# A change to a kernel

A Trainium2 kernel in raw Bass. Each change is traced through the code before it is run; then its result is given, and at the end why.

## The inputs

From the reference program:

~~~python
kernel_name = 'mk_seq_postln_d1_jaxref_r8_d7ed37'
~~~

The reference program's inputs, by name, type and shape:

~~~text
L0_attn_x: float32 [4, 1024, 128]
L0_attn_W_in: float32 [128, 416]
L0_attn_conv_k: float32 [4, 1, 160]
L0_attn_theta: float32 [1, 1, 32, 4, 8]
L0_attn_decay_slopes: float32 [28]
L0_attn_anchor_slopes: float32 [4]
L0_attn_score_scale: float32 [32]
L0_attn_W_re: float32 [4, 4]
L0_attn_W_im: float32 [4, 4]
L0_attn_norm_scale: float32 [8]
L0_attn_W_out: float32 [128, 128]
L0_ffn_router_w: float32 [8, 128]
L0_ffn_w_fc: float32 [8, 512, 128]
L0_ffn_w_proj: float32 [8, 128, 512]
L0_ffn_shared_fc: float32 [512, 128]
L0_ffn_shared_proj: float32 [128, 512]
~~~

## The kernel

This version passes the check below. Parts that the changes do not touch are left out, as marked.

~~~python
from contextlib import ExitStack
import concourse.bass as bass
from concourse import mybir
ALU = mybir.AluOpType
ACT = mybir.ActivationFunctionType
AX = mybir.AxisListType
F32 = mybir.dt.float32
F32R = mybir.dt.float32r
I32 = mybir.dt.int32
U32 = mybir.dt.uint32
P = 128
D = 128
B, L = 4, 1024
TPB = L // P
NT = B * TPB
K, H, M, KQ = 32, 4, 8, 4
REP = K // KQ
KH = K * H
# ... lines 19 to 21 left out
HALO = TAPS - 1
E, FF = 8, 512
FC = FF // P
NE = E + 1
GT = 4
NG = NT // GT
NTOK = B * L
NINV = 2
ROWS = 256
# ... lines 31 to 36 left out
def build(nc, x, W_in, conv_k, theta, decay_slopes, anchor_slopes, score_scale, W_re, W_im,
          norm_scale, W_out, router_w, w_fc, w_proj, shared_fc, shared_proj, tables, out):
    ctx = ExitStack()
    def sb(name, shape, dt=F32, c=ctx):
        return c.enter_context(nc.sbuf_tensor(name, shape, dt))
    def ps(name, shape, c):
        return c.enter_context(nc.psum_tensor(name, shape, F32))
    with ctx:
        x_tok = sb("x_tok", [P, NT + 1, D])
        xT = sb("xT", [P, 2, B, HALO + L + P], F32R)
        y_all = sb("y_all", [P, NT, KH])
        p_tok = sb("p_tok", [P, TPB, B, K])
        inv_den = sb("inv_den", [P, TPB, B, K])
        ident = sb("ident", [P, P])
        tri = sb("tri", [P, P])
# ... lines 52 to 54 left out
        w_out = sb("w_out", [P, D])
        routerT = sb("routerT", [P, E])
        half_pi = sb("half_pi", [P, 1])
        rows = sb("rows", [P, P + NT])
        x1_dram = nc.dram_tensor("x1_scratch", (NTOK, D), F32, kind="Internal").ap()
        pick_dram = nc.dram_tensor("pick_scratch", (2 * NTOK, D), F32, kind="Internal").ap()
        setup(nc, x, W_in, conv_k, theta, decay_slopes, anchor_slopes, score_scale, W_re, W_im,
# ... lines 62 to 68 stand in the diff
          thblk, w_out, routerT, half_pi, rows):
    with ExitStack() as c:
        def sb(name, shape, dt=F32):
            return c.enter_context(nc.sbuf_tensor("setup_" + name, shape, dt))
        def ps(name, shape):
            return c.enter_context(nc.psum_tensor("setup_" + name, shape, F32))
        def sem(name):
            return c.enter_context(nc.semaphore("setup_" + name))
# ... lines 77 to 122 left out
        x_high = sem("x_high")
        x_low = sem("x_low")
# ... lines 125 to 134 left out
        block = c.enter_context(nc.Block())
        N_SMALL = 7
        @block.sync
        def _(sp_):
            sp_.dma_start(ident[:], tables[:, 0:P]).then_inc(ident_in, 16)
            for b in range(B):
                sp_.dma_start(x_tok[:, b * TPB:(b + 1) * TPB, :],
                              x[b].rearrange("(j p) d -> p j d", p=P)).then_inc(x_in[b], 16)
            sp_.dma_start(tri[:], tables[:, P:2 * P]).then_inc(tabs_in, 16)
            sp_.dma_start(dist[:], tables[:, 2 * P:2 * P + L]).then_inc(tabs_in, 16)
            sp_.dma_start(rows[:], tables[:, 2 * P + L:]).then_inc(tabs_in, 16)
            sp_.wait_ge(tabs_in, 48)
        @block.scalar
        def _(act):
            act.dma_start(w_in[:], W_in).then_inc(w_arrived, 16)
            with nc.allow_non_contiguous_dma(reason="small parameter rows"):
# ... lines 151 to 162 left out
                act.dma_start(w_out[:], W_out).then_inc(small_in, 16)
                act.dma_start(r_w[:], router_w).then_inc(small_in, 16)
            for g in range(2 * B):
                act.wait_ge(x_turned, g + 1)
                b, half = g // 2, g % 2
                nc.scalar.copy(xT[:, 0, b, HALO + half * 512:HALO + (half + 1) * 512], pst[g % 2][:]
                               ).then_inc(x_high, 1)
# ... lines 170 to 177 left out
            nc.scalar.copy(wconv[:, 0], wconv_f[:]).then_inc(made_high, 1)
            act.wait_ge(made, 2)
            nc.scalar.copy(thblk[:, 0], th_f[:]).then_inc(made_high, 1)
# ... lines 181 to 183 left out
            nc.scalar.copy(p_tok[:].rearrange("p j b k -> p (j b k)"), pp[:]).then_inc(p_kept, 1)
            act.wait_ge(made, 3)
            nc.scalar.copy(wq[:, 0], wq_f[:].rearrange("p i q m -> p (i q m)")).then_inc(made_high, 1)
        @block.gpsimd
        def _(pool):
# ... lines 189 to 216 left out
            nc.gpsimd.tensor_tensor(wq_f[:, 1], wq_f[:, 1], wq_t[:, 1], ALU.subtract).then_inc(made, 1)
# ... lines 218 to 224 left out
        def _(pe):
            pe.wait_ge(ident_in, 16)
            def turn(g):
# ... lines 228 to 230 left out
                if g >= 2:
                    pe.wait_ge(x_low, g - 1)
# ... lines 233 to 236 left out
            def scores(b):
                pe.wait_ge(x_low, 2 * b + 2)
# ... lines 239 to 258 left out
            nc.tensor.transpose(pt[:, 0:E], r_w[:], ident[0:E, 0:E]).then_inc(r_turned, 1)
# ... lines 260 to 274 left out
        def _(dve):
# ... lines 276 to 292 left out
            nc.vector.tensor_tensor(ws[:, 1], ws_f[:], ws[:, 0].bitcast(F32), ALU.subtract).then_inc(folded, 1)
# ... lines 294 to 296 left out
            def low(g):
                b, half = g // 2, g % 2
                dve.wait_ge(x_high, g + 1)
                hi = xT[:, 0, b, HALO + half * 512:HALO + (half + 1) * 512]
                nc.vector.tensor_tensor(xT[:, 1, b, HALO + half * 512:HALO + (half + 1) * 512],
                                        pst[g % 2][:], hi.bitcast(F32), ALU.subtract).then_inc(x_low, 1)
# ... lines 303 to 353 left out
            for j in range(1, TPB - 1):
                dve.wait_ge(cum_done, j)
                nc.vector.tensor_tensor(cum[:, j], cum[:, j - 1], pt_v[:, j], ALU.add).then_inc(cum_done, 1)
# ... lines 357 to 361 left out
def memory(nc, xT, y_all, p_tok, inv_den, tri, wconv, wq, thblk, half_pi):
    with ExitStack() as c:
        def sb(name, shape, dt=F32):
            return c.enter_context(nc.sbuf_tensor("memory_" + name, shape, dt))
        def ps(name, shape):
            return c.enter_context(nc.psum_tensor("memory_" + name, shape, F32))
        def sem(name):
            return c.enter_context(nc.semaphore("memory_" + name))
# ... lines 370 to 406 left out
        block = c.enter_context(nc.Block())
# ... lines 408 to 416 left out
        def _(pe):
# ... lines 418 to 465 left out
            def body(step, first, last):
                for b in range(B):
                    if not (last and b + 3 >= B):
                        phases(*ahead(step, b, 3))
                    if not last:
                        values(*ahead(step, b, 4))
                    sums(step, b, first, last)
            steps(pe, front, body)
        @block.scalar
        def _(act):
            def k_part(step, b, lead=False):
# ... lines 477 to 480 left out
                nc.scalar.copy(k_st[:, s, 0, :], pk[:]).then_inc(k_high, 1)
            def rounding(step, b, lead=False):
# ... lines 483 to 490 left out
                nc.scalar.copy(query[:, b, :], pq[:]).then_inc(q_kept, 1)
# ... lines 492 to 503 left out
            def rows(step, b, h, first):
# ... lines 505 to 537 left out
        def _(dve):
# ... lines 539 to 549 left out
            def fraction(step, b, lead=False):
# ... lines 551 to 554 left out
                nc.vector.scalar_tensor_tensor(frac[:, s, :], rounded[:, s, :], -ROUND, ph[:],
                                               ALU.add, ALU.subtract).then_inc(frac_done, 1)
# ... lines 557 to 587 left out
            def body(step, first, last):
                if not first:
                    dve.wait_ge(inverted, 1)
                for b in range(B):
                    if not (last and b + 3 >= B):
                        fraction(*ahead(step, b, 3))
                    if not last:
                        x_part(*ahead(step, b, 4))
                        k_part(*ahead(step, b, 4))
                    read_out(step, b, first)
            steps(dve, front, body)
        @block.gpsimd
        def _(pool):
            def weigh(step, b, lead, first):
# ... lines 602 to 611 left out
                if not first:
                    pool.wait_ge(wfeat_done, i + 1)
                    pool.wait_ge(rows_kept, 2 * (i - B) + 2)
                    nc.gpsimd.sem_inc(carry_due, 1)
                    pool.dma_start(wfeat[0:1, s].rearrange("p h c -> p (h c)"),
                                   last_rows[P - 1:P, b, :], accum_op=ALU.add).then_inc(carried[b], 16)
            for b in range(B):
                weigh(0, b, b < 2, True)
# ... lines 620 to 626 stand in the diff
        w2 = ctx.enter_context(nc.sbuf_tensor("w2", [P, NE, FC, D], F32))
        logits = ctx.enter_context(nc.sbuf_tensor("logits", [P, NT, E], F32))
        weight = ctx.enter_context(nc.sbuf_tensor("weight", [P, 2, NT], F32))
# ... lines 630 to 641 stand in the diff
            return c.enter_context(nc.sbuf_tensor("project_" + name, shape, dt))
        def ps(name, shape):
            return c.enter_context(nc.psum_tensor("project_" + name, shape, F32))
        def sem(name):
            return c.enter_context(nc.semaphore("project_" + name))
        w_nat = sb("w_nat", [P, 2, 2, FC, D])
        sy = sb("sy", [P, GT * KH])
        syT = sb("syT", [P, GT, P])
        res = sb("res", [P, GT, D])
        stats = sb("stats", [P, GT, 6])
        mv = sb("mv", [P, GT, 2])
        std = sb("std", [P, GT])
        rstd = sb("rstd", [P, GT])
# ... lines 655 to 669 stand in the diff
        w_low = sem("w_low")
        silu_done = sem("silu_done")
        sy_ready = sem("sy_ready")
# ... lines 673 to 679 left out
        rstd_done = sem("rstd_done")
        xn_done = sem("xn_done")
        xnT_done = sem("xnT_done")
# ... lines 683 to 696 stand in the diff
            front()
            body(0, 0, 2)
            body(1, 1, 2)
            with eng.Fori(2, NG - 3, 2) as g:
                body(g, 0, 2)
                body(g + 1, 1, 2)
            body(NG - 2, 0, 1)
            body(NG - 1, 1, 0)
        @block.sync
        def _(sp):
# ... lines 707 to 712 left out
            def body(g, s, left):
                if left:
                    sp.wait_ge(turned, 2 * g + 2)
                    load(g + 2, 1 - s, w_fc[bass.ds(g + 1, 1), :, :].rearrange("o f d -> (o f) d"),
                         w_proj[bass.ds(g + 1, 1), :, :].rearrange("o d f -> (o d) f"))
                sp.wait_ge(xn_done, g + 1)
                sp.dma_start(x1_dram[bass.ds(g * (GT * P), GT * P), :].rearrange("(t p) d -> p t d", p=P), xn[:, s]
                             ).then_inc(stored[s], 16)
# ... lines 721 to 724 left out
        def _(pe):
# ... lines 726 to 736 left out
            def turn_y(g):
                pe.wait_ge(sy_ready, g + 1)
                if not (isinstance(g, int) and g == 0):
                    pe.wait_ge(res_done, g)
                for t in range(GT):
                    last = nc.tensor.transpose(pa[:, t * P:(t + 1) * P], sy[:, t * KH:(t + 1) * KH], ident[:])
                last.then_inc(yT_done, 1)
            def proj(g):
                pe.wait_ge(yT_kept, g + 1)
                for t in range(GT):
                    last = nc.tensor.matmul(pa[:, t * D:(t + 1) * D], syT[:, t, :], w_out[:], start=True, stop=True)
# ... lines 748 to 753 stand in the diff
            def route_x(g):
                pe.wait_ge(xnT_kept, g + 1)
                if not (isinstance(g, int) and g == 0):
                    pe.wait_ge(log_kept, g)
# ... lines 758 to 782 stand in the diff
                proj(0)
                turn_y(1)
                turn_x(0, 0)
# ... lines 786 to 793 stand in the diff
                    turn_x(g + 1, 1 - s)
                turn(g + 1, s, 16 * (g - s) + 32 + 32 * s)
                if left > 1:
# ... lines 797 to 803 stand in the diff
            def keep(n, e):
                act.wait_ge(turned, 2 * n + 1)
                nc.scalar.copy(w1[:, 0, bass.ds(e, 1), :].rearrange("p o f -> p (o f)"), pw[0][:]).then_inc(w_kept, 1)
                act.wait_ge(turned, 2 * n + 2)
                nc.scalar.copy(w2[:, bass.ds(e, 1)].rearrange("p o c d -> p (o c d)"), pw[1][:]).then_inc(w_kept, 1)
            def keep_y(g):
                act.wait_ge(yT_done, g + 1)
                nc.scalar.copy(syT[:].rearrange("p t c -> p (t c)"), pa[:]).then_inc(yT_kept, 1)
# ... lines 812 to 831 stand in the diff
            def front():
                silu(0)
                silu(1)
                keep_y(0)
                for n in range(2, NG):
                    silu(n)
# ... lines 838 to 865 stand in the diff
            def low(n, e):
                dve.wait_ge(w_kept, 2 * n + 1)
                nc.vector.tensor_tensor(w1[:, 1, bass.ds(e, 1), :].rearrange("p o f -> p (o f)"), pw[0][:],
                                        w1[:, 0, bass.ds(e, 1), :].rearrange("p o f -> p (o f)").bitcast(F32),
                                        ALU.subtract).then_inc(w_low, 1)
            def take_y(g, first):
                if first:
                    dve.wait_ge(silu_done, 1)
                else:
                    dve.wait_ge(silu_done, 2 if isinstance(g, int) and g == 1 else NG)
# ... lines 876 to 878 left out
            def measure(g, first):
# ... lines 880 to 890 left out
                nc.vector.sem_inc(stats_due, 1)
# ... lines 892 to 895 left out
                dve.wait_ge(std_done, g + 1)
                nc.vector.reciprocal(rstd[:], std[:]).then_inc(rstd_done, 1)
            def normalise(g, s):
# ... lines 899 to 915 stand in the diff
                nc.vector.tensor_copy(logits[:, bass.ds(g * GT, GT), :].rearrange("p t e -> p (t e)"), pl[:]
                                      ).then_inc(log_kept, 1)
            def front():
                take_y(0, True)
                take_y(1, False)
                measure(0, True)
# ... lines 922 to 928 stand in the diff
                keep_logits(0)
            def body(g, s, left):
# ... lines 931 to 937 stand in the diff
                if left:
# ... lines 939 to 947 stand in the diff
def route(nc, logits, tri, rows, weight, take, put, expert):
    TP = 8
    TURNS = 2 * NT // TP
    COLS = SLOTS + SLOTS % 2
    MOST = NTOK // ROWS
    with ExitStack() as c:
        def sb(name, shape, dt=F32):
            return c.enter_context(nc.sbuf_tensor("route_" + name, shape, dt))
        def ps(name, shape):
            return c.enter_context(nc.psum_tensor("route_" + name, shape, F32))
        def sem(name):
            return c.enter_context(nc.semaphore("route_" + name))
# ... lines 960 to 996 left out
        block = c.enter_context(nc.Block())
# ... lines 998 to 1006 left out
        def _(act):
            act.wait_ge(shifted, 1)
            nc.scalar.activation(prob[:], tmp[:], ACT.Exp).then_inc(exp_done, 1)
        @block.tensor
        def _(pe):
# ... lines 1012 to 1015 left out
            def body(n, s, first, last):
                pe.wait_ge(hotA, n + 1)
                pe.wait_ge(hotB, n + 1)
                for u in range(TP):
                    end = nc.tensor.matmul(plist[:], oneA[:, s, u, :], oneB[:, s, u, :], start=(first and u == 0),
                                           stop=(last and u == TP - 1))
                end.then_inc(listed, 1)
# ... lines 1023 to 1030 left out
        def _(pool):
            vv = val[:].rearrange("p r i -> p (r i)")
            def body(n, s, first):
                pool.wait_ge(hotH, n + 1)
                if not first:
                    pool.wait_ge(listed, n - 1)
                nc.gpsimd.tensor_tensor(oneB[:, s], oneH[:, s],
                                        vv[:, bass.ds(n * TP, TP)].unsqueeze(2).broadcast_to([P, TP, COLS]), ALU.mult
                                        ).then_inc(hotB, 1)
            pool.wait_ge(valued, 1)
            turns(pool, body)
        @block.vector
        def _(dve):
# ... lines 1044 to 1058 left out
            nc.vector.tensor_tensor(tmp[:], logits[:], over_e(mx[:, 0]), ALU.subtract).then_inc(shifted, 1)
# ... lines 1060 to 1071 left out
            nc.vector.tensor_tensor(sel[:], oh[:, 0], oh[:, 1], ALU.add).then_inc(sel_done, 1)
# ... lines 1073 to 1107 left out
            def body(n, s, first):
                if not first:
                    dve.wait_ge(listed, n - 1)
                nc.vector.tensor_tensor(oneA[:, s], iota.unsqueeze(1).broadcast_to([P, TP, P]),
                                        lv[:, bass.ds(n * TP, TP)].unsqueeze(2).broadcast_to([P, TP, P]), ALU.is_equal
                                        ).then_inc(hotA, 1)
                if not first:
                    dve.wait_ge(hotB, n - 1)
                nc.vector.tensor_tensor(oneH[:, s], iota[:, 0:COLS].unsqueeze(1).broadcast_to([P, TP, COLS]),
                                        hv[:, bass.ds(n * TP, TP)].unsqueeze(2).broadcast_to([P, TP, COLS]),
                                        ALU.is_equal).then_inc(hotH, 1)
# ... lines 1119 to 1122 left out
            link(nc.vector.tensor_tensor(sl[:, 1], sl[:, 1], sl[:, 0], ALU.max))
            link(nc.vector.tensor_scalar(sl[:, 1], sl[:, 1], -1.0, None, ALU.add))
            nc.vector.tensor_scalar(take[:, 0:SLOTS], sl[:, 1], 0.0, None, ALU.max)
            link(nc.vector.tensor_scalar(sl[:, 2], sl[:, 0], 0.0, float(NTOK), ALU.is_lt, ALU.mult))
# ... lines 1127 to 1135 stand in the diff
        def ps(name, shape):
            return c.enter_context(nc.psum_tensor("routed_" + name, shape, F32))
        def sem(name):
            return c.enter_context(nc.semaphore("routed_" + name))
        take_st = sb("take_st", [P, U, HALVES], U32)
        put_st = sb("put_st", [P, U, HALVES], U32)
        xg = sb("xg", [P, U, HALVES, D])
        xs = sb("xsr", [P, 2, 2, ROWS], F32R)
        w1c = sb("w1c", [P, U, 2, FF], F32R)
        w2c = sb("w2c", [P, U, FC, D])
# ... lines 1146 to 1154 stand in the diff
        scatter_due = sem("scatter_due")
        gathered = [sem(f"gathered{u}") for u in range(U)]
        scattered = [sem(f"scattered{u}") for u in range(U)]
        turned = sem("x_turned_r")
        x_high = sem("x_high_r")
        x_low = sem("x_low_r")
        w_ready = sem("w_ready")
        up_done = sem("up_done_r")
        rel_done = sem("rel_done_r")
# ... lines 1164 to 1180 stand in the diff
            return isinstance(t, int) and t < n
        def passes(t, u):
            return (16 * HALVES // U) * (t - u) + 16 * HALVES
        @block.gpsimd
        def _(pool):
            def gather(t, u):
                pool.wait_ge(take_ready, t + 1)
                if not early(t, U):
                    pool.wait_ge(turned, t - U + 1)
                pool.sem_inc(gather_due, 1)
                for h in range(HALVES):
                    nc.gpsimd.indirect_dma_start(
                        out=xg[:, u, h, :], out_offset=None, in_=x1_dram,
                        in_offset=bass.IndirectOffsetOnAxis(ap=take_st[:, u, h:h + 1], axis=0)
                    ).then_inc(gathered[u], 16)
# ... lines 1196 to 1202 stand in the diff
                pool.wait_ge(put_ready, t + 1)
                pool.sem_inc(scatter_due, 1)
                for h in range(HALVES):
                    nc.gpsimd.indirect_dma_start(
                        out=pick_dram, in_=ob[:, u, h, :], in_offset=None,
                        out_offset=bass.IndirectOffsetOnAxis(ap=put_st[:, u, h:h + 1], axis=0),
                        bounds_check=2 * NTOK - 1, oob_is_err=False).then_inc(scattered[u], 16)
            tiles(pool, front, body)
            for u in range(U):
                pool.wait_ge(scattered[u], 16 * HALVES * len(range(u, TILES, U)))
        @block.tensor
        def _(pe):
            def turn(t, u):
                pe.wait_ge(gathered[u], passes(t, u))
                if not early(t, 2):
                    pe.wait_ge(x_low, t - 1)
                for h in range(HALVES):
                    last = nc.tensor.transpose(px[u % 2][:, h * P:(h + 1) * P], xg[:, u, h, :], ident[:])
                last.then_inc(turned, 1)
            def up(t, u):
                s = u % 2
                pe.wait_ge(x_low, t + 1)
                pe.wait_ge(w_ready, t + 1)
                for q in range(FC):
                    if q % 2 == 0 and not early(t, 2):
                        pe.wait_ge(rel_done, 2 * (t - 2) + q // 2 + 1)
                    for m, (a, w) in enumerate(((0, 0), (1, 0), (0, 1))):
                        last = nc.tensor.matmul(ph[s][:, q * ROWS:(q + 1) * ROWS], w1c[:, u, w, q * P:(q + 1) * P],
                                                xs[:, s, a, :], start=(m == 0), stop=(m == 2))
                    if q % 2:
                        last.then_inc(up_done, 1)
            def down(t, u):
                s = u % 2
                pe.wait_ge(hid_done, 2 * t + 2)
                if not early(t, 2):
                    pe.wait_ge(kept, t - 1)
                for h in range(HALVES):
                    for q in range(FC):
                        last = nc.tensor.matmul(po[s][:, h * D:(h + 1) * D],
# ... lines 1242 to 1257 stand in the diff
            def high(t, u):
                act.wait_ge(turned, t + 1)
                if not early(t, 2):
                    act.wait_ge(up_done, 2 * (t - 2) + 2)
                nc.scalar.copy(xs[:, u % 2, 0, :], px[u % 2][:]).then_inc(x_high, 1)
            def rectified(t, u):
                s = u % 2
                for h in range(2):
                    o = h * 2 * ROWS
                    act.wait_ge(up_done, 2 * t + h + 1)
                    if not early(t, 1):
                        act.wait_ge(hid_done, 2 * t + h - 1)
                    nc.scalar.activation(rel[:, h, :], ph[s][:, o:o + 2 * ROWS], ACT.Relu).then_inc(rel_done, 1)
            def squared(t, u):
                s = u % 2
                for h in range(2):
                    o = h * 2 * ROWS
                    act.wait_ge(rel_done, 2 * t + h + 1)
# ... lines 1276 to 1293 stand in the diff
            def take_part(t, u):
                if not early(t, U):
                    dve.wait_ge(gathered[u], passes(t - U, u))
                nc.vector.tensor_copy(take_st[:, u, :], take[:, bass.ds(t * HALVES, HALVES)]).then_inc(take_ready, 1)
            def put_part(t, u):
                if not early(t, U):
                    dve.wait_ge(scattered[u], passes(t - U, u))
                nc.vector.tensor_copy(put_st[:, u, :], put[:, bass.ds(t * HALVES, HALVES)]).then_inc(put_ready, 1)
            def weights(t, u):
                e = dve.value_load(expert[0:1, bass.ds(t, 1)], min_val=0, max_val=E - 1)
                if not early(t, U):
                    dve.wait_ge(down_done, t - U + 1)
                nc.vector.tensor_copy(w1c[:, u], w1[:, :, bass.ds(e, 1), :].rearrange("p a o f -> p a (o f)").bitcast(F32))
                nc.vector.tensor_copy(w2c[:, u], w2[:, bass.ds(e, 1)].rearrange("p o c d -> p (o c) d")
                                      ).then_inc(w_ready, 1)
            def low(t, u):
# ... lines 1310 to 1316 stand in the diff
                for t in range(2):
# ... lines 1318 to 1324 stand in the diff
                    weights(t + 3, (u + 3) % U)
                if not beyond(t, 2):
                    low(t + 2, (u + 2) % U)
                dve.wait_ge(down_done, t + 1)
                if not early(t, U):
                    dve.wait_ge(scattered[u], passes(t - U, u))
# ... lines 1331 to 1336 stand in the diff
        def sb(name, shape, dt=F32):
            return c.enter_context(nc.sbuf_tensor("finish_" + name, shape, dt))
        def sem(name):
            return c.enter_context(nc.semaphore("finish_" + name))
        pick = sb("pick", [P, 2, 2, GT, D])
        one = sb("one", [P, 2, GT, D])
        two = sb("two", [P, 2, GT, D])
        res = sb("resf", [P, 2, GT, D])
# ... lines 1345 to 1365 left out
        block = c.enter_context(nc.Block())
        def groups(eng, front, body):
            front()
            body(0, 0)
            body(1, 1)
            with eng.Fori(2, NG - 3, 2) as g:
                body(g, 0)
                body(g + 1, 1)
            body(NG - 2, 0)
            body(NG - 1, 1)
        def early(g, n):
            return isinstance(g, int) and g < n
        @block.sync
        def _(sp):
# ... lines 1380 to 1387 left out
            def store(g, s):
                sp.wait_ge(xo_done, g + 1)
                sp.wait_ge(xo_part, g + 1)
                sp.dma_start(ov[bass.ds(g * GT, GT)].rearrange("j p d -> p j d"), xo[:, s]).then_inc(stored[s], 16)
# ... lines 1392 to 1403 left out
        def _(pool):
            def body(g, s):
                pool.wait_ge(picked[s], 16 * (g - s) + 32)
                if not early(g, 2):
                    pool.wait_ge(res_done, g - 1)
                wv = weight[:, 0, bass.ds(g * GT, GT)].unsqueeze(2).broadcast_to([P, GT, D])
                nc.gpsimd.tensor_tensor(one[:, s], pick[:, s, 0], wv, ALU.mult).then_inc(one_scaled, 1)
                pool.wait_ge(one_scaled, g + 1)
                nc.gpsimd.tensor_tensor(one[:, s], one[:, s], y_all[:, bass.ds(g * GT, GT), :], ALU.add
                                        ).then_inc(one_done, 1)
            groups(pool, lambda: None, body)
        @block.scalar
        def _(act):
# ... lines 1417 to 1438 left out
            def body(g, s):
                root(g, s)
                if not (isinstance(g, int) and g >= NG - 2):
                    second(g + 2, s)
                normalise(g, s)
            groups(act, front, body)
        @block.vector
        def _(dve):
            nc.vector.memset(eps[:], EPS).then_inc(eps_set, 1)
            def add(g, s):
# ... lines 1449 to 1453 left out
                nc.vector.tensor_tensor(res[:, s], one[:, s], two[:, s], ALU.add).then_inc(res_done, 1)
            def measure(g, s):
# ... lines 1456 to 1460 left out
                nc.vector.sem_inc(stats_done, 1)
# ... lines 1462 to 1464 left out
            def invert(g, s):
# ... lines 1466 to 1473 left out
                nc.vector.tensor_scalar(xo[:, s, t, :], res[:, s, t, :], mv[:, s, t, 0:1], rstd[:, s, t:t + 1],
                                        ALU.subtract, ALU.mult).then_inc(xo_part, 1)
# ... lines 1476 to 1478 left out
            def body(g, s):
                more = not (isinstance(g, int) and g == NG - 1)
                if more:
                    add(g + 1, 1 - s)
                invert(g, s)
                if more:
                    measure(g + 1, 1 - s)
# ... lines 1486 to 1510 left out
~~~

## The check

Each version is built for the chip and then run in the instruction-level simulator with its race detector on. The run must end, and the outputs must be finite and agree with the reference within bounds. A version can fail by a data race, a semaphore race, a deadlock, NaN or inf, wrong values, a read of memory that it has not written, or a refusal by the build. The simulator fills memory that was never written with NaN and refuses most reads of bytes that still belong to an earlier tile.

## Change 1, to the kernel above

~~~diff
--- before.py
+++ after.py
@@ -62,7 +62,8 @@
               norm_scale, W_out, router_w, tables, x_tok, xT, p_tok, inv_den, ident, tri, wconv, wq,
               thblk, w_out, routerT, half_pi, rows)
         memory(nc, xT, y_all, p_tok, inv_den, tri, wconv, wq, thblk, half_pi)
-        mixture(nc, x_tok, y_all, ident, tri, rows, w_out, routerT, w_fc, w_proj, shared_fc, shared_proj,
+        x1T = xT[:].rearrange("p a b l -> p a (b l)")[:, :, 0:NTOK]
+        mixture(nc, x_tok, x1T, y_all, ident, tri, rows, w_out, routerT, w_fc, w_proj, shared_fc, shared_proj,
                 x1_dram, pick_dram, out)
 def setup(nc, x, W_in, conv_k, theta, decay_slopes, anchor_slopes, score_scale, W_re, W_im,
           norm_scale, W_out, router_w, tables, x_tok, xT, p_tok, inv_den, ident, tri, wconv, wq,
@@ -620,7 +621,7 @@
             with pool.Fori(1, TPB) as step:
                 for b in range(B):
                     weigh(step, b, False, False)
-def mixture(nc, x_tok, y_all, ident, tri, rows, w_out, routerT, w_fc, w_proj, shared_fc, shared_proj,
+def mixture(nc, x_tok, x1T, y_all, ident, tri, rows, w_out, routerT, w_fc, w_proj, shared_fc, shared_proj,
             x1_dram, pick_dram, out):
     with ExitStack() as ctx:
         w1 = ctx.enter_context(nc.sbuf_tensor("w1", [P, 2, NE, FF], F32R))
@@ -630,12 +631,12 @@
         take = ctx.enter_context(nc.sbuf_tensor("take", [P, SLOTS + ROWS // P], U32))
         put = ctx.enter_context(nc.sbuf_tensor("put", [P, SLOTS], U32))
         expert = ctx.enter_context(nc.sbuf_tensor("expert", [1, TILES], I32))
-        project(nc, x_tok, y_all, ident, w_out, routerT, w_fc, w_proj, shared_fc, shared_proj, w1, w2,
+        project(nc, x_tok, x1T, y_all, ident, w_out, routerT, w_fc, w_proj, shared_fc, shared_proj, w1, w2,
                 logits, x1_dram)
         route(nc, logits, tri, rows, weight, take, put, expert)
-        routed(nc, ident, w1, w2, take, put, expert, x1_dram, pick_dram)
+        routed(nc, x1T, y_all, ident, w1, w2, take, put, expert, x1_dram, pick_dram)
         finish(nc, y_all, weight, pick_dram, out)
-def project(nc, x_tok, y_all, ident, w_out, routerT, w_fc, w_proj, shared_fc, shared_proj, w1, w2,
+def project(nc, x_tok, x1T, y_all, ident, w_out, routerT, w_fc, w_proj, shared_fc, shared_proj, w1, w2,
             logits, x1_dram):
     with ExitStack() as c:
         def sb(name, shape, dt=F32):
@@ -655,15 +656,10 @@
         eps = sb("eps", [P, 1])
         xn = sb("xn", [P, 2, GT, D])
         xnT = sb("xnT", [P, GT, P])
-        xs = sb("xs", [P, 2, 2, GT * P], F32R)
-        rel = sb("rel", [P, FC, GT * P])
-        hid = sb("hid", [P, FC, GT * P])
         pw = [ps(f"pw{m}", [P, 512]) for m in range(2)]
         pa = ps("pa", [P, 512])
         pb = ps("pb", [P, 512])
         pl = ps("pl", [P, GT * E])
-        phid = [ps(f"phid{i}", [P, GT * P]) for i in range(2)]
-        pout = ps("pout", [P, GT * D])
         w_in = [sem(f"w_in_slot{i}") for i in range(2)]
         turned = sem("w_turned")
         w_kept = sem("w_kept")
@@ -683,14 +679,9 @@
         xnT_kept = sem("xnT_kept")
         xs_high = sem("xs_high")
         xs_done = sem("xs_done")
+        x1_kept = sem("x1_kept")
         log_done = sem("log_done")
         log_kept = sem("log_kept")
-        up_done = sem("up_done")
-        rel_done = sem("rel_done")
-        hid_done = sem("hid_done")
-        hid_act = sem("hid_act")
-        down_done = sem("down_done")
-        acc_done = sem("acc_done")
         stored = [sem(f"stored{i}") for i in range(2)]
         block = c.enter_context(nc.Block())
         def groups(eng, front, body):
@@ -748,6 +739,8 @@
                 last.then_inc(proj_done, 1)
             def turn_x(g, s):
                 pe.wait_ge(xn_done, g + 1)
+                if not (isinstance(g, int) and g == 0):
+                    pe.wait_ge(xs_done, g)
                 for t in range(GT):
                     last = nc.tensor.transpose(pb[:, t * P:(t + 1) * P], xn[:, s, t, :], ident[:])
                 last.then_inc(xnT_done, 1)
@@ -758,25 +751,6 @@
                 for t in range(GT):
                     last = nc.tensor.matmul(pl[:, t * E:(t + 1) * E], xnT[:, t, :], routerT[:], start=True, stop=True)
                 last.then_inc(log_done, 1)
-            def up(g, s, q, first):
-                if q == 0:
-                    pe.wait_ge(xs_done, g + 1)
-                if not (first and q < 2):
-                    pe.wait_ge(rel_done, g * FC + q - 1)
-                for m, (a, w) in enumerate(((0, 0), (1, 0), (0, 1))):
-                    last = nc.tensor.matmul(phid[q % 2][:], w1[:, w, E, q * P:(q + 1) * P], xs[:, s, a, :],
-                                            start=(m == 0), stop=(m == 2))
-                last.then_inc(up_done, 1)
-            def down(g, first):
-                pe.wait_ge(hid_done, (g + 1) * (FC - 1))
-                pe.wait_ge(hid_act, g + 1)
-                if not first:
-                    pe.wait_ge(acc_done, g)
-                for t in range(GT):
-                    for q in range(FC):
-                        last = nc.tensor.matmul(pout[:, t * D:(t + 1) * D], hid[:, q, t * P:(t + 1) * P],
-                                                w2[:, E, q, :], start=(q == 0), stop=(q == FC - 1))
-                last.then_inc(down_done, 1)
             def front():
                 turn(0, 1, 32, True)
                 turn_y(0)
@@ -786,8 +760,6 @@
                 proj(1)
                 route_x(0)
             def body(g, s, left):
-                for q in range(FC):
-                    up(g, s, q, isinstance(g, int) and g == 0)
                 if left > 1:
                     turn_y(g + 2)
                 if left:
@@ -797,7 +769,6 @@
                     proj(g + 2)
                 if left:
                     route_x(g + 1)
-                down(g, isinstance(g, int) and g == 0)
             groups(pe, front, body)
         @block.scalar
         def _(act):
@@ -812,20 +783,13 @@
             def root(g):
                 act.wait_ge(var_done, g + 1)
                 nc.scalar.activation(std[:], mv[:, :, 1], ACT.Sqrt, bias=eps[:]).then_inc(std_done, 1)
-            def keep_x(g, first):
+            def keep_x(g, s):
                 act.wait_ge(xnT_done, g + 1)
-                if not first:
+                if not (isinstance(g, int) and g == 0):
                     act.wait_ge(log_done, g)
-                    act.wait_ge(xs_done, g)
                 nc.scalar.copy(xnT[:].rearrange("p t c -> p (t c)"), pb[:]).then_inc(xnT_kept, 1)
-            def relu(g, q, first):
-                act.wait_ge(up_done, g * FC + q + 1)
-                if q == 0 and not first:
-                    act.wait_ge(down_done, g)
-                nc.scalar.activation(rel[:, q, :], phid[q % 2][:], ACT.Relu).then_inc(rel_done, 1)
-            def square(g):
-                act.wait_ge(rel_done, g * FC + FC)
-                nc.scalar.activation(hid[:, FC - 1, :], rel[:, FC - 1, :], ACT.Square).then_inc(hid_act, 1)
+                nc.scalar.copy(x1T[:, 0, bass.ds(g * (GT * P), GT * P)], pb[:]).then_inc(xs_high, 1)
+                nc.scalar.copy(y_all[:, bass.ds(g * GT, GT), :], xn[:, s]).then_inc(x1_kept, 1)
             def silu(n):
                 v = y_all[:, n * GT:(n + 1) * GT, :]
                 nc.scalar.activation(v, v, ACT.Silu).then_inc(silu_done, 1)
@@ -838,28 +802,17 @@
                 keep(0, E)
                 root(0)
                 keep_y(1)
-                keep_x(0, True)
+                keep_x(0, 0)
                 root(1)
             def body(g, s, left):
-                for q in range(FC):
-                    relu(g, q, isinstance(g, int) and g == 0)
                 if left > 1:
                     keep_y(g + 2)
-                square(g)
                 if left:
-                    keep_x(g + 1, False)
+                    keep_x(g + 1, 1 - s)
                 keep(g + 1, g)
                 if left > 1:
                     root(g + 2)
             groups(act, front, body)
-        @block.gpsimd
-        def _(pool):
-            def body(g, s, left):
-                for q in range(FC - 1):
-                    pool.wait_ge(rel_done, g * FC + q + 1)
-                    nc.gpsimd.tensor_tensor(hid[:, q, :], rel[:, q, :], rel[:, q, :], ALU.mult
-                                            ).then_inc(hid_done, 1)
-            groups(pool, lambda: None, body)
         @block.vector
         def _(dve):
             nc.vector.memset(eps[:], EPS)
@@ -899,17 +852,16 @@
                 dve.wait_ge(rstd_done, g + 1)
                 if not (isinstance(g, int) and g < 2):
                     dve.wait_ge(stored[s], 8 * (g - s))
-                    dve.wait_ge(acc_done, g - 1)
+                    dve.wait_ge(x1_kept, g - 1)
+                    dve.wait_ge(xnT_done, g - 1)
                 for t in range(GT):
                     last = nc.vector.tensor_scalar(xn[:, s, t, :], res[:, t, :], mv[:, t, 0:1], rstd[:, t:t + 1],
                                                    ALU.subtract, ALU.mult)
                 last.then_inc(xn_done, 1)
-            def split(g, s):
-                dve.wait_ge(xnT_kept, g + 1)
-                xv = xnT[:].rearrange("p t c -> p (t c)")
-                nc.vector.tensor_copy(xs[:, s, 0, :], xv).then_inc(xs_high, 1)
+            def low_x(g):
                 dve.wait_ge(xs_high, g + 1)
-                nc.vector.tensor_tensor(xs[:, s, 1, :], xv, xs[:, s, 0, :].bitcast(F32), ALU.subtract
+                cols = bass.ds(g * (GT * P), GT * P)
+                nc.vector.tensor_tensor(x1T[:, 1, cols], pb[:], x1T[:, 0, cols].bitcast(F32), ALU.subtract
                                         ).then_inc(xs_done, 1)
             def keep_logits(g):
                 dve.wait_ge(log_done, g + 1)
@@ -922,7 +874,7 @@
                 low(0, E)
                 invert(0)
                 normalise(0, 0)
-                split(0, 0)
+                low_x(0)
                 measure(1, False)
                 invert(1)
                 normalise(1, 1)
@@ -931,7 +883,7 @@
                 if left > 1:
                     take_y(g + 2, False)
                 if left:
-                    split(g + 1, 1 - s)
+                    low_x(g + 1)
                 low(g + 1, g)
                 if left > 1:
                     measure(g + 2, False)
@@ -939,9 +891,6 @@
                     keep_logits(g + 1)
                 if left > 1:
                     invert(g + 2)
-                dve.wait_ge(down_done, g + 1)
-                nc.vector.tensor_tensor(y_all[:, bass.ds(g * GT, GT), :].rearrange("p t c -> p (t c)"), pout[:],
-                                        xn[:, s].rearrange("p t c -> p (t c)"), ALU.add).then_inc(acc_done, 1)
                 if left > 1:
                     normalise(g + 2, s)
             groups(dve, front, body)
@@ -1127,9 +1076,10 @@
             link(nc.vector.tensor_tensor(sl[:, 1], sl[:, 1], sl[:, 2], ALU.add))
             link(nc.vector.tensor_scalar(sl[:, 2], sl[:, 0], 0.0, float(4 * NTOK), ALU.is_equal, ALU.mult))
             nc.vector.tensor_tensor(put[:], sl[:, 1], sl[:, 2], ALU.add)
-def routed(nc, ident, w1, w2, take, put, expert, x1_dram, pick_dram):
+def routed(nc, x1T, y_all, ident, w1, w2, take, put, expert, x1_dram, pick_dram):
     HALVES = ROWS // P
     U = 4
+    HF = FC // 2
     with ExitStack() as c:
         def sb(name, shape, dt=F32):
             return c.enter_context(nc.sbuf_tensor("routed_" + name, shape, dt))
@@ -1146,9 +1096,15 @@
         rel = sb("relr", [P, 2, 2 * ROWS])
         hid = sb("hidr", [P, 2, FC * ROWS])
         ob = sb("ob", [P, U, HALVES, D])
-        px = [ps(f"px{i}", [P, ROWS]) for i in range(2)]
+        srel = sb("srel", [P, 2, HF * ROWS])
+        shid = sb("shid", [P, FC * ROWS])
+        px2 = ps("px", [P, 2, ROWS])
+        px = [px2[:, i, :] for i in range(2)]
         ph = [ps(f"phr{i}", [P, FC * ROWS]) for i in range(2)]
-        po = [ps(f"por{i}", [P, HALVES * D]) for i in range(2)]
+        po2 = ps("por", [P, 2, HALVES * D])
+        po = [po2[:, i, :] for i in range(2)]
+        sph = ps("sph", [P, HF * ROWS])
+        spo = ps("spo", [P, HALVES * D])
         take_ready = sem("take_ready")
         put_ready = sem("put_ready")
         gather_due = sem("gather_due")
@@ -1164,17 +1120,24 @@
         hid_done = sem("hid_done_r")
         down_done = sem("down_done_r")
         kept = sem("kept")
+        HEAD = 2
+        s_up_done = sem("s_up_done")
+        s_rel_done = sem("s_rel_done")
+        s_hid_done = sem("s_hid_done")
+        s_down_done = sem("s_down_done")
+        s_added = sem("s_added")
         block = c.enter_context(nc.Block())
         LAST = TILES // U * U if TILES % U else TILES - U
+        assert (LAST - U) * ROWS // 2 == NTOK
         def tiles(eng, front, body):
             front()
             for u in range(U):
-                body(u, u)
+                body(u, u, None)
             with eng.Fori(U, LAST - U + 1, U) as t:
                 for u in range(U):
-                    body(t + u, u)
+                    body(t + u, u, t + (u - U))
             for u in range(TILES - LAST):
-                body(LAST + u, u)
+                body(LAST + u, u, None)
         def beyond(t, n):
             return isinstance(t, int) and t + n >= TILES
         def early(t, n):
@@ -1196,7 +1159,7 @@
             def front():
                 for t in range(U):
                     gather(t, t)
-            def body(t, u):
+            def body(t, u, k):
                 if not beyond(t, U):
                     gather(t + U, u)
                 pool.wait_ge(kept, t + 1)
@@ -1242,16 +1205,41 @@
                                                 hid[:, s, q * ROWS + h * P:q * ROWS + (h + 1) * P],
                                                 w2c[:, u, q, :], start=(q == 0), stop=(q == FC - 1))
                 last.then_inc(down_done, 1)
+            def shared_up(k, h):
+                pe.wait_ge(s_rel_done, k + HEAD)
+                for q in range(HF):
+                    c0 = (h * HF + q) * P
+                    for m, (a, w) in enumerate(((0, 0), (1, 0), (0, 1))):
+                        last = nc.tensor.matmul(sph[:, q * ROWS:(q + 1) * ROWS], w1[:, w, E, c0:c0 + P],
+                                                x1T[:, a, bass.ds((k - h) * P, ROWS)], start=(m == 0), stop=(m == 2))
+                last.then_inc(s_up_done, 1)
+            def shared_down(k):
+                pe.wait_ge(s_hid_done, k + HEAD + 1)
+                pe.wait_ge(s_added, k + HEAD - 1)
+                for h in range(HALVES):
+                    for q in range(FC):
+                        last = nc.tensor.matmul(spo[:, h * D:(h + 1) * D],
+                                                shid[:, q * ROWS + h * P:q * ROWS + (h + 1) * P],
+                                                w2[:, E, q, :], start=(q == 0), stop=(q == FC - 1))
+                last.then_inc(s_down_done, 2)
             def front():
+                nc.tensor.sem_inc(s_up_done, HEAD)
+                nc.tensor.sem_inc(s_down_done, HEAD)
                 turn(0, 0)
                 turn(1, 1)
                 up(0, 0)
-            def body(t, u):
+            def body(t, u, k):
+                if k is not None and u % 2:
+                    shared_up(k, 1)
                 if not beyond(t, 1):
                     up(t + 1, (u + 1) % U)
+                if k is not None and u % 2 == 0:
+                    shared_up(k, 0)
                 if not beyond(t, 2):
                     turn(t + 2, (u + 2) % U)
                 down(t, u)
+                if k is not None and u % 2:
+                    shared_down(k)
             tiles(pe, front, body)
         @block.scalar
         def _(act):
@@ -1276,18 +1264,38 @@
                     if h == 0 and not early(t, 2):
                         act.wait_ge(down_done, t - 1)
                     nc.scalar.activation(hid[:, s, o:o + 2 * ROWS], rel[:, h, :], ACT.Square).then_inc(hid_done, 1)
+            def shared_relu(k, h):
+                act.wait_ge(s_up_done, k + HEAD + 1)
+                act.wait_ge(s_hid_done, k + HEAD - 1)
+                nc.scalar.activation(srel[:, h, :], sph[:], ACT.Relu).then_inc(s_rel_done, 1)
+            def shared_square(k, h):
+                act.wait_ge(s_rel_done, k + HEAD + 1)
+                act.wait_ge(s_down_done, k - h + HEAD)
+                nc.scalar.activation(shid[:, h * HF * ROWS:(h + 1) * HF * ROWS], srel[:, h, :], ACT.Square
+                                     ).then_inc(s_hid_done, 1)
             def front():
+                nc.scalar.sem_inc(s_rel_done, HEAD)
+                nc.scalar.sem_inc(s_hid_done, HEAD)
                 high(0, 0)
                 high(1, 1)
                 rectified(0, 0)
                 squared(0, 0)
-            def body(t, u):
+            def body(t, u, k):
+                if k is not None and u % 2:
+                    shared_relu(k, 1)
                 if not beyond(t, 1):
                     rectified(t + 1, (u + 1) % U)
+                if k is not None:
+                    if u % 2:
+                        shared_square(k, 1)
+                    else:
+                        shared_relu(k, 0)
                 if not beyond(t, 2):
                     high(t + 2, (u + 2) % U)
                 if not beyond(t, 1):
                     squared(t + 1, (u + 1) % U)
+                if k is not None and u % 2 == 0:
+                    shared_square(k, 0)
             tiles(act, front, body)
         @block.vector
         def _(dve):
@@ -1310,7 +1318,13 @@
                 dve.wait_ge(x_high, t + 1)
                 nc.vector.tensor_tensor(xs[:, u % 2, 1, :], px[u % 2][:], xs[:, u % 2, 0, :].bitcast(F32), ALU.subtract
                                         ).then_inc(x_low, 1)
+            def shared_add(k):
+                dve.wait_ge(s_down_done, k + HEAD + 1)
+                v = y_all[:, bass.ds(k - 1, HALVES), :]
+                nc.vector.tensor_tensor(v, spo[:].rearrange("p (h d) -> p h d", h=HALVES), v, ALU.add
+                                        ).then_inc(s_added, 2)
             def front():
+                nc.vector.sem_inc(s_added, HEAD)
                 for t in range(4):
                     take_part(t, t)
                 put_part(0, 0)
@@ -1318,7 +1332,7 @@
                     weights(t, t)
                     low(t, t)
                 weights(2, 2)
-            def body(t, u):
+            def body(t, u, k):
                 if not beyond(t, 4):
                     take_part(t + 4, u)
                 if not beyond(t, 3):
@@ -1331,6 +1345,8 @@
                 nc.vector.tensor_copy(ob[:, u].rearrange("p h d -> p (h d)"), po[u % 2][:]).then_inc(kept, 1)
                 if not beyond(t, 1):
                     put_part(t + 1, (u + 1) % U)
+                if k is not None and u % 2:
+                    shared_add(k)
             tiles(dve, front, body)
 def finish(nc, y_all, weight, pick_dram, out):
     with ExitStack() as c:
~~~

### Trace

1. The hunks in order:
 - The caller: `x1T`, a view of `xT` (F32R, its first NTOK columns per half), goes to `mixture`, `project` and `routed`.
 - `project` allocations: SBUF `xs`, `rel`, `hid` and PSUM `phid`, `pout` go. Six semaphores go and `x1_kept` comes.
 - `project` PE: `turn_x` waits on `xs_done`; `up` and `down` go.
 - `project` ACT: `keep_x` writes `xnT`, `x1T[:, 0]` and `y_all`; `relu` and `square` go. The Pool block goes.
 - `project` DVE: `normalise` gets new waits, `split` becomes `low_x`, and the accumulate goes.
 - `routed` allocations: `srel` and `shid` are added. `px` and `po` become halves of `px2` and `po2`. `sph`, `spo`, five semaphores and an assert are added.
 - `routed` loops: PE, ACT and DVE gain the shared expert, indexed by `k`.

2. Does `x1T` hold the right bytes? `xT` is [P, 2, B, HALO+L+P], so (b l) is contiguous and longer than 4096. Group g writes columns 512g to 512g+511, with column t*128+p for token (t, p). `x1_dram` is stored in that same order. All eight groups write both halves before `routed` reads them. The last reader of the old contents is `memory`, an earlier block. No unwritten read is found.

3. Can `turn_x(g)` overwrite `pb` early? It waits `xs_done >= g`, so `low_x(g-1)` has finished. That in turn waited `xs_high >= g`, raised by the second ACT copy from `pb`. The first copy is covered by `xnT_kept`, which `route_x(g-1)` awaited earlier on PE. ACT and DVE never read `pb` together, because DVE waits for ACT's last `pb` read.

4. `xnT` and `xn`. `keep_x(g)` waits `log_done >= g`, so `route_x(g-1)` has read the old `xnT`. `normalise(2,0)` waits `stored[0] >= 16`, `x1_kept >= 1` and `xnT_done >= 1`: all readers of group 0. `normalise(3,1)` waits 16, 2 and 2, and a middle group waits g-1, which is group g-2. These counts match.

5. The copy into `y_all` for group g: could it precede `take_y(g)` reading the silu output? `xnT_done` for g follows `xn_done`, then the projection, then `sy_ready`, so `take_y(g)` is earlier. All `silu(n)` stand earlier on ACT, in front().

6. Deadlock in `project`, trip 0. PE issues `turn_y(2)`, `turn_x(1)`, the weight turn, `proj(2)`, `route_x(1)`. ACT issues `keep_y(2)`, `keep_x(1)`, `keep(1,0)`, `root(2)`. DVE issues `take_y(2)`, `low_x(1)`, `low`, `measure(2)`, `invert(2)`, `normalise(2)`. `turn_x(1)` needs `xs_done >= 1`, set in front by `low_x(0)`. `low_x(1)` needs `keep_x(1)`, which needs `turn_x(1)` and `log_done >= 1`, issued in front by `route_x(0)`. Each wait points backwards, and no printed wait on a removed semaphore remains.

7. Indices of `k` in `routed`. The printed assert requires LAST = 36. `Fori(4, 33, 4)` gives t = 4..32, so k = t+u-4 runs 0..31. Pair (0,1) covers tokens 0..255 and pair (30,31) covers 3840..4095. `shared_add(1)` touches `y_all` tiles 0 and 1; `shared_add(31)` touches 30 and 31. The values line up.

8. Shared semaphores, HEAD = 2.
 - `shared_up(k)` waits `s_rel_done >= k+2`, i.e. k relus done, so `sph` is free.
 - `shared_relu` waits `s_up_done >= k+3` and `s_hid_done >= k+1`, so square k-2 has freed its `srel` half.
 - `shared_square` waits `s_down_done >= k-h+2`; for k = 2 or 3 that is 4, reached by the first pair's down.
 - `shared_down(1)` waits `s_hid_done >= 4` (both squares) and `s_added >= 2` (the head). For k = 31 it waits 34 and 32.
 - `shared_add(1)` waits `s_down_done >= 4`.

 Each semaphore is raised by one engine only. In issue order, PE at odd u does `shared_up`, `up`, `turn`, `down`, `shared_down`; ACT does `shared_relu`, `rectified`, `shared_square`, `high`, `squared`. `shared_down` needs only squares issued ahead of or beside it. No cycle appears.

9. Operands and space. `shared_add` has one PSUM input. The matmuls pair F32R with F32R and F32 with F32. SBUF grows by 4 KiB each for `srel` and `shid` over the old `routed`, while `project` sheds 24 KiB. The visible `routed` tensors sum to about 191 KiB, and the small unseen ones leave room under the 208 KiB that the Trainium skill (SBUF) gives.

10. PSUM in `routed`: why the merging? `ph` takes two 4 KiB tensors, four banks. With `px2`, `po2`, `sph` and `spo` the count is exactly eight. `px2` is 2*256*4 = 2048 bytes, one bank, with `px[0]` and `px[1]` in its halves; `po2` likewise. The Trainium skill (PSUM) says TensorE writing and another engine reading one bank and quadrant at once raise a collision, even at disjoint columns. Bank order must now hold across both halves.

11. `px` in the steady state: `turn(t+2)` stands behind `up(t+1)`, which waits `x_low >= t+2`. So DVE and, through `x_high`, ACT have finished with the other half. That is safe. In front PE issues `turn(0,0)`, `turn(1,1)`, `up(0,0)`. `turn(1,1)` waits only for `gathered[1]`, while `high(0,0)` starts at `turned >= 1`. PE can write `px[1]` while ACT reads `px[0]` in the same bank. Also `low(0,0)` on DVE and `high(1,1)` on ACT are unordered reads of that bank.

12. `po`: `down(t)` waits `kept >= t-1`, which is the copy of t-2, the same half. The DVE copy of `po[t%2]` waits `down_done >= t+1` and, past the first U, `scattered`. Does anything order it before `down(t+1)`? PE passes `up(t+2)`, needing `low(t+2)`, but DVE issues that `low` before the copy. `turn(t+3)` needs only `low(t+1)`, and `hid_done` comes from ACT. For t = 0, `down(1)` waits no `kept` at all. So PE writes one half of the bank while DVE may read the other, on every trip. No printed line closes it.

13. Weighing: arithmetic, counts and issue order hold. The fault is that the halves of `px2` and `po2` share banks under waits written for separate buffers. It is first possible at `turn(1,1)` against `high(0,0)`, then at `down(t+1)` against the copy of `po`. The forecast is a PSUM bank conflict; the doubt is whether disjoint columns of one bank are reported.

Verdict before the run: it fails with a data race (chance of passing: 42 in 100).

### Result

The version failed with a data race.

~~~text
PsumBankConflict: PSUM bank conflict (core 0): PE WRITE(routed_px) and the earlier Activation READ(routed_px) both use PSUM bank 0, partitions 0-31, and nothing orders them: the earlier instruction is Activation instruction #346 and engine PE is only synchronized with Activation instructions through #345.
Prior Instruction I-3591 : ACT TensorCopy wait:S[routed_x_turned_r]>=1 out=[dt.float32r@routed_xsr_set:[[1024, 128], [1, 256]]] in=[dt.float32@routed_px_set:[[512, 128], [1, 256]]]  update:S[routed_x_high_r]++1
Current Instruction I-3137 :  PE Matmult wait:S[routed_gathered1]>=32 out=[dt.float32@routed_px_set+256:[[512, 128], [1, 128]]] in=[dt.float32@ident_set:[[128, 128], [1, 128]], dt.float32@routed_xg_set+256:[[1024, 128], [1, 128]]] start_tensor_calc=True stop_tensor_calc=True is_transpose=True tile_size=(128, 128) tile_position=(0, 0) 
~~~

## Trying a fix

Step 11 found it: the PE write to `routed_px` at offset 256 (I-3137) is `turn(1, 1)`, and the Activation read (I-3591, #346) is `high(0, 0)`. Both halves need one-buffer waits. Step 12's `down` needs the same, through `kept`, for `po2`.

~~~diff
--- before.py
+++ after.py
@@ -1178,6 +1178,6 @@
             def turn(t, u):
                 pe.wait_ge(gathered[u], passes(t, u))
-                if not early(t, 2):
-                    pe.wait_ge(x_low, t - 1)
+                if not early(t, 1):
+                    pe.wait_ge(x_low, t)
                 for h in range(HALVES):
                     last = nc.tensor.transpose(px[u % 2][:, h * P:(h + 1) * P], xg[:, u, h, :], ident[:])
@@ -1198,6 +1198,6 @@
                 s = u % 2
                 pe.wait_ge(hid_done, 2 * t + 2)
-                if not early(t, 2):
-                    pe.wait_ge(kept, t - 1)
+                if not early(t, 1):
+                    pe.wait_ge(kept, t)
                 for h in range(HALVES):
                     for q in range(FC):
~~~

`turn(t)` now follows `low(t-1)`, so `high(t)` does too, and `down(t)` follows the copy of t-1. The new risk is deadlock. `low(0, 0)` needs only `turn(0, 0)` and `high(0, 0)`. The copy of t-1 stands behind `low(t+1)`, whose `turn(t+1)` PE issued one body earlier. Every wait points backwards and no bank is added. The remaining doubt is a fault in the shared expert's loop, which the first message may have hidden. Chance of passing: 86 in 100.

The patched version passed the check.

The pass confirms both waits together, with no deadlock and no second fault in the shared expert's loop; the `kept` hunk was not tested alone, and the patched version was not run on a chip. The patch cures the fault. It gives up `turn(1, 1)` beside the readers of `px[0]`, and `down(t)` beside the copy of t - 1. The `x_low` wait adds order only in `front()`: later, `up(t+1)` already stands ahead of `turn(t+2)`.

## Why change 1 failed

The deciding rule is in the message and the Trainium skill's PSUM page: two engines must not use one bank and 32-partition quadrant at once, even at disjoint columns.

The same waits stood in the passing kernel. There `px` and `po` were two PSUM tensors each, and the pass implies separate banks.

On a chip (not run), an overlap would raise `PSUM_COLLISION` and mostly give the read wrong data, by that page. Nothing printed rules the overlap out.

The trace in hindsight. Step 11 decided it; step 10's bank count led there. The recount agrees: 1 + 4 + 1 + 1 + 1 = 8 banks, LAST = 36, k 0 to 31.

Step 5 leans on left-out lines for `sy_ready`, and step 9 guesses that unseen tensors are small. Step 6's list for DVE leaves out `keep_logits(1)`, between `measure(2)` and `invert(2)`; it waits for `route_x(1)`, which waits for nothing that DVE issues later, so no cycle arises. The result settles the doubt over disjoint columns of one bank: they are reported.

Step 12's second fault, `down(t+1)` against the `po` copy, never showed in a run, because the first run stopped at `px`. It follows from the code, since `down(t)` awaited `kept` only to t - 1, so `down(t+1)` did not wait for the copy of t. The patched version lacks it: `down` waits `kept` >= t from t = 1.

To carry over. When two PSUM buffers are merged into halves of one bank, recheck every wait that was written for separate buffers, front trips included. Where they share a quadrant, one engine's access to one half and another engine's access to the other half must be ordered, in either direction, and this includes reads against reads.
